# A change to a kernel

A Trainium2 kernel in Tile for eight cores. Each change is traced through the code before it is run; then its result is given, and at the end why.

## The inputs

From the reference program:

~~~python
kernel_name = 'mk_conv_preact_d2_conv_nchw192_b24503'
~~~

The reference program's inputs, by name, type and shape, before any split over the cores:

~~~text
x: bfloat16 [8, 192, 64, 64]
L0_conv_w1: bfloat16 [24, 192]
L0_conv_b1: bfloat16 [24]
L0_conv_a1: bfloat16 [1]
L0_conv_w2: bfloat16 [24, 192]
L0_conv_b2: bfloat16 [24]
L0_conv_a2: bfloat16 [1]
L0_conv_wa: bfloat16 [192, 192]
L0_conv_ba: bfloat16 [192]
L0_conv_aa: bfloat16 [1]
L1_conv_m0: bfloat16 [192, 3, 1]
L1_conv_m1: bfloat16 [192, 3, 3]
L1_conv_m2: bfloat16 [192, 3, 3]
L1_conv_m3: bfloat16 [192, 1, 3]
L1_conv_b0: bfloat16 [192, 3, 1]
L1_conv_b1: bfloat16 [192, 3, 1]
L1_conv_b2: bfloat16 [192, 3, 1]
L1_conv_b3: bfloat16 [192, 1, 1]
L1_conv_f0: bfloat16 [192, 3, 1]
L1_conv_f1: bfloat16 [192, 3, 1]
L1_conv_f2: bfloat16 [192, 3, 1]
~~~

## The kernel

This version passes the check below. Parts that the changes do not touch are left out, as marked.

~~~python
from contextlib import ExitStack
import ml_dtypes
import numpy as np
import concourse.bass as bass
from concourse import mybir
BF = mybir.dt.bfloat16
F = mybir.dt.float32
I32 = mybir.dt.int32
AF = mybir.ActivationFunctionType
ALU = mybir.AluOpType
AX = mybir.AxisListType
ENG = mybir.EngineType
NSET = 9
UNITS = [(0, k) for k in range(8)] + [(4 + i, 0) for i in range(4)] + [(t, k) for t in range(1, 4) for k in range(8)] + [(8, 7)]
NU = len(UNITS)
PACK = [(u // 3, u % 3) for u in range(33)] + [(11, 0), (11, 1), (12, 0), (12, 1)]
NPACK = 13
NDR = 6
GSC = 1.0 / (6.0 * 4096)
GN1 = (3072.0, 2560.0)
SAFE = 3600.0
def input_shard_spec():
    return {"x": (("core_a", "core_b", "hbm"), None, None, None)}
def _chan(t, r):
    c = r % 42
    if t < 4:
        return 42 * t + c
    if t < 8:
        return 168 + 6 * (t - 4) + c % 6
    return 168 + c if c < 24 else None
SEL = []
for _t in range(NSET):
    for _h in range(2):
        if any(_chan(_t, r) is not None and _chan(_t, r) // 96 == _h for r in range(42)):
            SEL.append((_t, _h))
def _consts():
    p96 = np.arange(96)
    g96 = (p96[:, None] // 6 == p96[None, :] // 6).astype(np.float32) / (6.0 * 4096)
    r = np.arange(126)
    mask = (r[:, None] % 42 == np.arange(42)[None, :]).astype(np.float32)
    big = np.zeros((128, 128 + 96 + 128 + 42 + 4 + 126 + 192), np.float32)
    big[:, 0:128] = np.eye(128, dtype=np.float32)
    big[:96, 128:224] = g96
    q = np.arange(128)
    krow = q % 32 < 24
    big[:, 224:352] = (krow[:, None] & krow[None, :] & (q[:, None] % 32 == q[None, :] % 32)) / 4096.0
    big[:126, 352:394] = mask
    for i in range(4):
        big[:, 394 + i] = (q // 32 == i) & (q % 32 < 24)
    sel = np.zeros((96, len(SEL), 126), np.float32)
    for n, (t, h) in enumerate(SEL):
        for rr in range(126):
            ch = _chan(t, rr)
            if ch is not None and ch // 96 == h:
                gbase = (ch % 96) // 6 * 6
                sel[gbase : gbase + 6, n, rr] = 1.0
    for h in range(2):
        big[:96, 524 + 96 * h : 620 + 96 * h] = g96 * GN1[h]
    big[:96, 398:524] = sel[:, 0, :] * GSC
    return big, sel.reshape(96, -1).astype(ml_dtypes.bfloat16)
def kernel(tc, ins, outs):
    nc = tc.nc
    out = outs[0]
    v, s, g, te, sy = nc.vector, nc.scalar, nc.gpsimd, nc.tensor, nc.sync
    big, sel = _consts()
    cdram = nc.inline_tensor(big, name="ktable")
    sdram = nc.inline_tensor(sel, name="kselect")
    odram = nc.inline_tensor(np.ones((1, 8192), dtype=ml_dtypes.bfloat16), name="kones")
    x = ins["x"].rearrange("b c h w -> (b c) (h w)")
    outc = out.rearrange("b c h w -> c b (h w)")
    with ExitStack() as top:
        cp = top.enter_context(tc.sbuf_pool(name="const", bufs=1))
        dp = top.enter_context(tc.tile_pool(name="dram", bufs=1, space=bass.MemoryType.DRAM))
        C = cp.tile([128, big.shape[1]], F, name="C")
        SL = cp.tile([96, len(SEL), 126], BF, name="SL")
        m3 = cp.tile([96, 2, 2, 3], BF, name="m3")
        mr = cp.tile([96, 2, 2], F, name="mr")
        wz = cp.tile([128, 512], BF, name="wz")
        v.memset(wz[:], 0.0)
        identb = cp.tile([128, 128], BF, name="identb")
        selb = cp.tile([128, 4], BF, name="selb")
        XR = cp.tile([126, 4, 4096], BF, name="XR")
        XS = cp.tile([126, 5, 512], BF, name="XS")
        x2pack = cp.tile([126, NPACK, 512], BF, name="x2pack")
        RW = cp.tile([126, NSET, 16], F, name="RW")
        WX = cp.tile([128, 2, NSET, 126], BF, name="WX")
        W1 = cp.tile([126, NSET, 126], BF, name="W1")
        W2 = cp.tile([128, NSET, 126], BF, name="W2")
        W3 = cp.tile([128, 2, NSET, 210], BF, name="W3")
        st2 = cp.tile([96, 2, 7, 6], F, name="st2")
        sa2 = cp.tile([96, 2, 2, 2], F, name="sa2")
        wk = top.enter_context(tc.sbuf_pool(name="l1w", bufs=2))
        xhs = [cp.tile([128, 512], BF, name=f"xh{i}") for i in range(3)]
        u1s = [cp.tile([128, 2, 512], BF, name=f"u1{i}") for i in range(4)]
        mv2 = cp.tile([96, 2, 2], F, name="mv2")
        me2 = cp.tile([96, 2, 2], F, name="me2")
        gm2 = cp.tile([126, NSET, 2], F, name="gm2")
        va2 = cp.tile([126, NSET], F, name="va2")
        rs2 = cp.tile([126, NSET], F, name="rs2")
        nm2 = cp.tile([126, NSET], F, name="nm2")
        sz = cp.tile([126, NSET], F, name="sz")
        bz = cp.tile([126, 2, NSET], F, name="bz")
        s.preload_act_table_set("natural_log_exp_and_others")
        x2d = dp.tile([192, 4096], BF, name="x2d")
        mhalf = cp.tile([128, NSET], F, name="mhalf")
        g.memset(mhalf[:], -0.5)
        ident = C[:, 0:128]
        g96 = C[:96, 128:224]
        kmean = C[:, 224:352]
        mask42 = C[:126, 352:394]
        with ExitStack() as att:
            ap = att.enter_context(tc.sbuf_pool(name="att", bufs=1))
            X = ap.tile([97, 2, 4096], BF, name="X")
            Q = ap.tile([128, 4096], BF, name="Q")
            K = ap.tile([128, 1024], BF, name="K")
            V = ap.tile([128, 32, 193], BF, name="V")
            def warm(dst, n):
                for _ in range(n):
                    te.matmul(dst, wz[:, 0:128], wz[:], start=True, stop=True)
            xh = x.rearrange("(h p) n -> p h n", p=96)
            w1n = ap.tile([64, 192], BF, name="w1n")
            wan = ap.tile([96, 2, 192], BF, name="wan")
            al = ap.tile([128, 3], BF, name="al")
            W = ap.tile([97, 2, 256], BF, name="W")
# ... lines 125 to 127 left out
            for k in range(4):
                eng = sy if k % 2 == 0 else s
                eng.dma_start(out=X[0:96, :, k * 1024 : (k + 1) * 1024], in_=xh[:, :, k * 1024 : (k + 1) * 1024])
            sy.dma_start(out=wan[:], in_=ins["L0_conv_wa"].rearrange("(h p) c -> p h c", p=96))
            sy.dma_start(out=C[:], in_=cdram[:, :])
            sy.dma_start(out=w1n[0:24, :], in_=ins["L0_conv_w1"][:, :])
            sy.dma_start(out=w1n[32:56, :], in_=ins["L0_conv_w2"][:, :])
            sy.dma_start(out=X[96:97, :, :].rearrange("p a b -> p (a b)"), in_=odram[:, :])
# ... lines 136 to 138 left out
            for i, nm in enumerate(("a1", "a2", "aa")):
                g.dma_start(out=al[:, i : i + 1], in_=ins["L0_conv_" + nm][:].unsqueeze(0).to_broadcast([128, 1]))
            R = ap.tile([96, 2, 43], BF, name="R")
            st1 = ap.tile([96, 2, 6, 6], F, name="st1")
            mv1 = ap.tile([96, 2, 2], F, name="mv1")
            sa1 = ap.tile([96, 3, 2], F, name="sa1")
            alf = ap.tile([128, 3], F, name="alf")
            var1 = ap.tile([96, 2], F, name="var1")
            rs1 = ap.tile([96, 2], F, name="rs1")
            nmp = ap.tile([96, 2, 2, 97], BF, name="nmp")
            nm1 = ap.tile([96, 2], F, name="nm1")
            g.memset(nmp[:], 0.0)
            NVP = 3
            sp = ap.tile([96, 2, 24], F, name="sp")
            e1 = ap.tile([96, 2, 24], F, name="e1")
            tf = ap.tile([96, 2, 9], F, name="tf")
            bb = ap.tile([96, 2, 10], F, name="bb")
            flag = ap.tile([1, 1], I32, name="flag")
            g.memset(V[:, :, 192:193], 1.0)
            sp_ = att.enter_context(tc.psum_pool(name="sps", bufs=3))
            mb = att.enter_context(tc.sbuf_pool(name="mb", bufs=2))
            with ExitStack() as pro:
                pp = pro.enter_context(tc.psum_pool(name="pro", bufs=1))
                pw = pro.enter_context(tc.sbuf_pool(name="prow", bufs=1))
                rl = pro.enter_context(tc.sbuf_pool(name="rl", bufs=3))
                jk = pw.tile([96, 1024], BF, name="jk")
                Y32 = pw.tile([128, 1024], F, name="Y32")
                Yq = pw.tile([128, 1024], BF, name="Yq")
                SQ = pw.tile([128, 2, 1024], BF, name="SQ")
                ks = pw.tile([128, 2], F, name="ks")
                km = pw.tile([128, 1], F, name="km")
                nkm = pw.tile([128, 1], F, name="nkm")
                nmx = pw.tile([128, 2], F, name="nmx")
                mx2 = pw.tile([1, 2], F, name="mx2")
                pro.enter_context(tc.manual_schedule(engines={ENG.PE, ENG.Activation, ENG.DVE, ENG.Pool}))
                scr = pp.tile([128, 512], F, name="scr", tag="scr")
                for t_ in xhs:
                    v.memset(t_[96:128], 1.0)
                warm(scr[:], 24)
                for i, (h, a, b) in enumerate(((0, 1024, 2048), (1, 1024, 2048), (1, 3584, 4096))):
                    s.activation(jk[:, 0 : b - a], X[0:96, h, a:b], AF.Identity, accum_out=sa1[:, i, 0:1])
                    s.activation(jk[:, 0 : b - a], X[0:96, h, a:b], AF.Square, accum_out=sa1[:, i, 1:2])
                for n, k in enumerate((0, 1, 4, 5, 6, 7)):
                    for h in range(2):
                        if (h, k) != (1, 7):
                            v.bn_stats(out=st1[:, h, n, :], in_=X[0:96, h, 512 * k : 512 * k + 512])
                    if k == 5:
                        v.tensor_copy(out=identb[:], in_=ident)
                        v.tensor_copy(out=selb[:], in_=C[:, 394:398])
                for h in (1, 0):
                    v.bn_aggr(out=mv1[:, h, :], in_=st1[:, h, 0 : 6 - h, :])
                v.tensor_tensor(out=var1[:], in0=mv1[:, :, 0], in1=mv1[:, :, 0], op=ALU.mult)
                v.tensor_tensor(out=mv1[:, :, 1], in0=mv1[:, :, 1], in1=var1[:], op=ALU.add)
                v.tensor_scalar(out=alf[:], in0=al[:], scalar1=-1.0, scalar2=1.0, op0=ALU.mult, op1=ALU.add)
                pts = []
                for h in range(2):
                    pt = sp_.tile([96, 256], BF, name="pt", tag="S")
                    te.transpose(pt[:, 0:64], w1n[:, 96 * h : 96 * h + 96], identb[:64, :64])
                    for n in range(2):
                        te.transpose(pt[:, 64 + 96 * n : 160 + 96 * n], wan[:, n, 96 * h : 96 * h + 96], identb[:96, :96])
                    pts.append(pt)
                warm(scr[:], 4)
                gs = pp.tile([96, 2, 2], F, name="gs", tag="small")
                te.matmul(gs[:].rearrange("p a b -> p (a b)"), g96, sa1[:, 0:2, :].rearrange("p a b -> p (a b)"), start=True, stop=False, skip_group_check=True)
                te.matmul(gs[:, 1, :], g96, sa1[:, 2, :], start=False, stop=False, skip_group_check=True)
                for h in range(2):
                    te.matmul(gs[:, h, :], C[:96, 524 + 96 * h : 620 + 96 * h], mv1[:, h, :], start=False, stop=True, skip_group_check=True)
                warm(scr[:], 7)
                v.tensor_scalar(out=nm1[:], in0=gs[:, :, 0], scalar1=-1.0, scalar2=None, op0=ALU.mult)
                v.tensor_tensor(out=var1[:], in0=nm1[:], in1=nm1[:], op=ALU.mult)
                v.tensor_tensor(out=var1[:], in0=gs[:, :, 1], in1=var1[:], op=ALU.subtract)
                v.tensor_scalar(out=var1[:], in0=var1[:], scalar1=0.0, scalar2=1e-5, op0=ALU.max, op1=ALU.add)
                g.tensor_tensor(out=rs1[:], in0=var1[:], in1=mhalf[:96, 0:2], op=ALU.pow)
                v.tensor_copy(out=nmp[:, :, 0, 96], in_=nm1[:])
                v.tensor_tensor(out=nmp[:, :, 1, 96], in0=nm1[:], in1=nmp[:, :, 0, 96], op=ALU.subtract)
                v.tensor_scalar(out=W[0:96, 0, :], in0=pts[0][:], scalar1=rs1[:, 0:1], scalar2=None, op0=ALU.mult)
                s.activation(W[0:96, 1, :], pts[1][:], AF.Identity, scale=rs1[:, 1:2])
                def qkmm(ps, d, c, h, b):
                    for a in range(4):
                        o0 = 1024 * a + 512 * b
                        te.matmul(ps[32 * a : 32 * a + 32, d, :], W[:, h, c : c + 32], X[:, h, o0 : o0 + 512], start=h == 0, stop=h == 1, skip_group_check=True)
                def qkev(ps, d, dst, **kw):
                    r = rl.tile([128, 512], F, name="r", tag="r")
                    s.activation(r[:], ps[:, d, :], AF.Relu, scale=-1.0)
                    v.scalar_tensor_tensor(out=dst, in0=r[:], scalar=alf[:, d : d + 1], in1=ps[:, d, :], op0=ALU.mult, op1=ALU.add, **kw)
                qkp = [sp_.tile([128, 2, 512], F, name="qkp", tag="S") for _ in range(2)]
                for b in range(2):
                    qkmm(qkp[b], 1, 32, 0, b)
                pbv = pp.tile([97, 256], F, name="pbv", tag="small")
                for i in range(4):
                    h, l = i // 2, i % 2
                    te.matmul(pbv[:], nmp[:, h, l, :], W[0:96, h, :], start=i == 0, stop=i == 3)
                v.tensor_copy(out=W[96:97, 1, :], in_=pbv[96:97, :])
                for b in range(2):
                    qkmm(qkp[b], 0, 0, 0, b)
                for b in range(2):
                    qkmm(qkp[b], 1, 32, 1, b)
                for b in range(2):
                    qkmm(qkp[b], 0, 0, 1, b)
                for b in range(2):
                    qkev(qkp[b], 1, Y32[:, 512 * b : 512 * b + 512], accum_out=ks[:, b : b + 1])
                for b in range(2):
                    c = slice(512 * b, 512 * b + 512)
                    qkev(qkp[b], 0, Yq[:, c])
                    if b == 0:
                        for a in range(4):
                            sy.dma_start(out=Q[32 * a : 32 * a + 32, c], in_=Yq[0:32, c])
                        pk = pp.tile([128, 2], F, name="pk", tag="small")
                        te.matmul(pk[:], kmean, ks[:], start=True, stop=True)
                        v.tensor_reduce(out=km[:], in_=pk[:], axis=AX.X, op=ALU.add)
                        v.tensor_scalar(out=nkm[:], in0=km[:], scalar1=-1.0, scalar2=None, op0=ALU.mult)
                        v.tensor_scalar(out=K[:, 0:512], in0=Y32[:, 0:512], scalar1=km[:], scalar2=None, op0=ALU.subtract)
                        s.activation(K[:, 512:1024], Y32[:, 512:1024], AF.Identity, bias=nkm[:])
                        v.tensor_tensor(out=SQ[:, 1, 0:512], in0=K[:, 0:512], in1=K[:, 0:512], op=ALU.mult)
                        s.activation(SQ[:, 1, 512:1024], K[:, 512:1024], AF.Square)
                    v.tensor_tensor(out=SQ[:, 0, c], in0=Yq[:, c], in1=Yq[:, c], op=ALU.mult)
                for b in range(4):
                    (sy if b % 2 == 0 else g).dma_start(out=Q[32 * b : 32 * b + 32, 512:1024], in_=Yq[0:32, 512:1024])
                for a in range(1, 4):
                    for b in range(4):
                        (sy if b % 2 == 0 else g).dma_start(out=Q[32 * b : 32 * b + 32, 1024 * a : 1024 * a + 1024], in_=Yq[32 * a : 32 * a + 32, :])
                def vmm(i, pool, tag):
                    pv = pool.tile([128, 2, 512], F, name="pv", tag=tag)
                    for b in range(4):
                        m = 8 * b + i
                        dst = pv[:, b // 2, 192 * (b % 2) : 192 * (b % 2) + 192]
                        for h in range(2):
                            te.matmul(dst, X[:, h, 128 * m : 128 * m + 128], W[:, h, 64:256], start=(h == 0 and b % 2 == 0), stop=h == 1, skip_group_check=True)
                    return pv
                def vout(i, pv, pool):
                    src = pv[:, :, 0:384]
                    r = pool.tile([128, 768], F, name="rv", tag="rv")
                    rv = r[:].rearrange("p (a c) -> p a c", a=2)
                    s.activation(rv, src, AF.Relu, scale=-1.0)
                    v.scalar_tensor_tensor(
                        out=V[:, 4 * i : 4 * i + 4, 0:192].rearrange("p (a b) c -> p a b c", a=2),
                        in0=rv.rearrange("p a (b c) -> p a b c", b=2), scalar=alf[:, 2:3],
                        in1=src.rearrange("p a (b c) -> p a b c", b=2), op0=ALU.mult, op1=ALU.add,
                    )
                pvs = [vmm(0, sp_, "S")]
                warm(scr[:], 2)
                pn = pp.tile([128, 2, 8, 4], F, name="pn", tag="small")
                for j in (1, 0):
                    for i in range(8):
                        te.matmul(pn[:, j, i, :], SQ[:, j, 128 * i : 128 * i + 128], selb[:], start=True, stop=True, skip_group_check=True)
                v.tensor_reduce(out=nmx[:], in_=pn[:], axis=AX.XY, op=ALU.max)
                pvs.append(vmm(1, sp_, "S"))
                vout(0, pvs[0], mb)
                pf = pp.tile([1, 2, 128], F, name="pf", tag="small")
                for n in range(2):
                    te.transpose(pf[:, n, :], nmx[:, n : n + 1], ident)
                v.tensor_reduce(out=mx2[:], in_=pf[:], axis=AX.X, op=ALU.max)
                v.tensor_scalar(out=flag[:], in0=mx2[:, 0:1], scalar1=mx2[:, 1:2], scalar2=SAFE, op0=ALU.mult, op1=ALU.is_gt)
                pvs.append(vmm(2, sp_, "S"))
                vout(1, pvs[1], mb)
                warm(scr[:], 8)
                for t_ in u1s:
                    g.memset(t_[96:128], 1.0)
                g.memset(W3[:], 0.0)
# ... lines 298 to 302 left out
            with tc.If(unsafe > 0):
                with ExitStack() as sl:
                    lp = sl.enter_context(tc.sbuf_pool(name="slow", bufs=1))
                    lq = sl.enter_context(tc.psum_pool(name="slowp", bufs=1))
                    Km = lp.tile([128, 4, 1024], BF, name="Km")
                    mcol = lp.tile([128, 1], F, name="mcol")
                    hb = lp.tile([128, 2], BF, name="hb")
                    Z = lp.tile([128, 128], BF, name="Z")
                    m8 = lp.tile([128, 8], F, name="m8")
                    for a in range(4):
                        v.tensor_scalar(out=Km[:, a, :], in0=K[:], scalar1=C[:, 394 + a : 395 + a], scalar2=None, op0=ALU.mult)
                    v.memset(Z[:], 0.0)
                    zr = Z[:].rearrange("p (a b) -> p a b", a=4)
                    with tc.For_i(0, 32) as i:
                        cols = bass.ds(i * 128, 128)
                        for j in range(8):
                            ps = lq.tile([128, 512], F, name="ps", tag=f"ps{j % 2}")
                            te.matmul(ps[:], Q[:, cols], Km[:, j // 2, 512 * (j % 2) : 512 * (j % 2) + 512], start=True, stop=True)
                            v.tensor_reduce(out=m8[:, j : j + 1], in_=ps[:], axis=AX.X, op=ALU.max)
                        v.tensor_reduce(out=mcol[:], in_=m8[:], axis=AX.X, op=ALU.max, negate=True)
                        v.tensor_copy(out=hb[:, 0:1], in_=mcol[:])
                        v.tensor_tensor(out=hb[:, 1:2], in0=mcol[:], in1=hb[:, 0:1], op=ALU.subtract)
                        v.tensor_copy(out=zr[:, :, 24:26], in_=hb[:].unsqueeze(1).to_broadcast([128, 4, 2]))
                        pt = lq.tile([128, 128], F, name="pt", tag="ps0")
                        te.matmul(pt[:], Z[:], identb[:], start=True, stop=True)
                        v.tensor_tensor(out=Q[:, cols], in0=pt[:], in1=Q[:, cols], op=ALU.add)
            with ExitStack() as loop:
                accp = loop.enter_context(tc.psum_pool(name="accp", bufs=1))
                pbuf = loop.enter_context(tc.sbuf_pool(name="pbuf", bufs=6))
                nbatch = 64
                Pt = {}
                acc = {}
                ON = {}
                def qk(b):
                    nb = b // 8
                    St = [sp_.tile([128, 2, 512], F, name="S", tag="S") for _ in range(2)]
                    for i in range(4):
                        te.matmul(
                            St[i // 2][:, i % 2, :],
                            K[32 * i : 32 * i + 32, 128 * (b % 8) : 128 * (b % 8) + 128],
                            Q[32 * i : 32 * i + 32, 512 * nb : 512 * nb + 512],
                            start=True, stop=True,
                        )
                    for i in range(2):
                        P = pbuf.tile([128, 2, 512], BF, name="P", tag="P")
                        s.activation(P[:], St[i][:], AF.Exp)
                        Pt[b, i] = P
                def pvm(b):
                    nb, m0 = b // 8, (b % 8) * 4
                    if m0 == 0:
                        acc[nb] = [accp.tile([128, 512], F, name=f"acc{i}", tag=f"acc{i}") for i in range(2)]
                        ON[nb] = mb.tile([128, 4, 192], BF, name="on")
                    for pr in range(2):
                        for i in range(4):
                            m = m0 + i
                            for n in range(2):
                                te.matmul(
                                    acc[nb][pr][:, 193 * n : 193 * n + 193],
                                    Pt[b, i // 2][:, i % 2, 256 * pr + 128 * n : 256 * pr + 128 * n + 128],
# ... lines 362 to 364 left out
                        if b % 8 == 7:
                            rec = mb.tile([128, 2], F, name="rec", tag=f"rec{pr}")
# ... lines 367 to 373 left out
                def tr(nb, prs=(0, 1)):
                    T = sp_.tile([128, 2, 512], F, name="T", tag="S")
# ... lines 376 to 387 left out
                    for h in range(2):
                        v.scalar_tensor_tensor(out=sls[h], in0=T[0:96, h, c0:c1], scalar=1.0, in1=sls[h], op0=ALU.mult, op1=ALU.add, accum_out=sa2[:, h, prs[0], 0:1])
                        jk2 = mb.tile([96, 256], BF, name="jk2")
                        s.activation(jk2[:], sls[h], AF.Square, accum_out=sa2[:, h, prs[0], 1:2])
                def spread(nb):
                    cols = slice(512 * nb, 512 * nb + 512)
                    sy.dma_start(out=x2d[:, cols].rearrange("(h p) n -> p h n", p=96), in_=X[0:96, :, cols])
                    for j in range(3):
                        sy.dma_start(out=XR[42 * j : 42 * j + 42, :, cols], in_=x2d[0:168, cols].rearrange("(t p) n -> p t n", p=42))
                        if nb < 7:
                            r0 = 42 * j + 6 * nb
                            sy.dma_start(out=XS[r0 : r0 + 6, 0:4, :], in_=x2d[168:192, cols].rearrange("(t p) n -> p t n", p=6))
                        else:
                            sy.dma_start(out=XS[42 * j : 42 * j + 24, 4, :], in_=x2d[168:192, cols])
                TB = ap.tile([96, 2, 3, 16], F, name="TB")
                BT = ap.tile([96, 2, 10], F, name="BT")
                BH = ap.tile([96, 2, 20], BF, name="BH")
                tab = dp.tile([192, 3, 16], F, name="tab")
                btab = dp.tile([20, 192], BF, name="btab")
                def pload():
                    col = 0
                    with nc.allow_non_contiguous_dma(reason="small parameter rows"):
                        for nm, wd in (("m0", 3), ("m1", 9), ("m2", 9), ("m3", 3), ("f0", 3), ("f1", 3), ("f2", 3), ("b0", 3), ("b1", 3), ("b2", 3), ("b3", 1)):
                            sy.dma_start(out=R[:, :, col : col + wd], in_=ins["L1_conv_" + nm].rearrange("(h p) a b -> p h (a b)", p=96))
                            col += wd
                    sy.dma_start(out=SL[:].rearrange("p a b -> p (a b)"), in_=sdram[:, :])
                def trans():
                    v.scalar_tensor_tensor(out=e1[:], in0=R[:, :, 0:24], scalar=-1.0, in1=R[:, :, 0:24], op0=ALU.mult, op1=ALU.min)
                    v.tensor_scalar(out=tf[:], in0=R[:, :, 24:33], scalar1=40.0, scalar2=-40.0, op0=ALU.min, op1=ALU.max)
                    s.activation(e1[:], e1[:], AF.Exp)
                    s.activation(tf[:], tf[:], AF.Exp, scale=2.0)
                    s.activation(e1[:], e1[:], AF.Ln, bias=1.0)
                def params():
# ... lines 421 to 425 left out
                    tmp = ap.tile([96, 2, 3, 3], F, name="tmp")
                    r3 = ap.tile([96, 2, 3], F, name="r3")
                    r1 = ap.tile([96, 2, 1], F, name="r1")
                    s0 = sp[:, :, 0:3]
                    b0, b1, b2, b3 = bb[:, :, 0:3], bb[:, :, 3:6], bb[:, :, 6:9], bb[:, :, 9:10]
                    def tt(o_, a, b, op):
                        v.tensor_tensor(out=o_, in0=a, in1=b, op=op)
                    bc = lambda a: a.unsqueeze(1).to_broadcast([96, 3, 3])
                    bj = lambda a: a.unsqueeze(2).to_broadcast([96, 3, 3])
                    for h in range(2):
# ... lines 436 to 445 left out
                        v.tensor_scalar(out=BT[:, h, 0:3], in0=r3[:, h], scalar1=-0.5, scalar2=None, op0=ALU.mult)
                        v.tensor_scalar(out=BT[:, h, 3:6], in0=r3[:, h], scalar1=0.5, scalar2=None, op0=ALU.mult)
                        tt(u_, M1, bc(b0[:, h]), ALU.mult)
                        v.tensor_reduce(out=r3[:, h], in_=u_, axis=AX.X, op=ALU.add)
                        tt(t_[:, :, 14], r3[:, h], b1[:, h], ALU.add)
                        tt(u_, M2, bc(t_[:, :, 14]), ALU.mult)
                        v.tensor_reduce(out=r3[:, h], in_=u_, axis=AX.X, op=ALU.add)
                        tt(BT[:, h, 6:9], r3[:, h], b2[:, h], ALU.add)
                        v.tensor_copy(out=t_[:, :, 15], in_=tf[:, h, 3:6])
                        tt(u_, M2t, bc(M3), ALU.mult)
                        v.tensor_reduce(out=t_[:, :, 9], in_=u_, axis=AX.X, op=ALU.add)
                        tt(t_[:, :, 10], M3, tf[:, h, 6:9], ALU.mult)
                        tt(r3[:, h], M3, BT[:, h, 6:9], ALU.mult)
                        v.tensor_reduce(out=r1[:, h], in_=r3[:, h], axis=AX.X, op=ALU.add)
                        tt(BT[:, h, 9:10], r1[:, h], b3[:, h], ALU.add)
                        v.tensor_copy(out=t_[:, :, 11], in_=s0[:, h])
                        v.scalar_tensor_tensor(out=t_[:, :, 12], in0=s0[:, h], scalar=-0.5, in1=b0[:, h], op0=ALU.mult, op1=ALU.add)
                        v.scalar_tensor_tensor(out=t_[:, :, 13], in0=s0[:, h], scalar=0.5, in1=b0[:, h], op0=ALU.mult, op1=ALU.add)
                    v.tensor_copy(out=BH[:, :, 0:10], in_=BT[:])
                    v.tensor_tensor(out=BH[:, :, 10:20], in0=BT[:], in1=BH[:, :, 0:10], op=ALU.subtract)
                    sy.dma_start(out=tab[:].rearrange("(h p) i c -> p h i c", p=96), in_=TB[:])
                    for j in range(3):
# ... lines 468 to 474 left out
                def biases():
                    T = sp_.tile([20, 2, 1024], BF, name="TB2", tag="S")
                    for h in range(2):
                        te.transpose(T[:, h, 0:96], BH[:, h, :], identb[:96, :96])
                    bs = ap.tile([20, 2, 96], BF, name="bs")
                    v.tensor_copy(out=bs[:], in_=T[:, :, 0:96])
                    sy.dma_start(out=btab[:, :], in_=bs[:].rearrange("p a b -> p (a b)"))
                    bv = btab[:, :].rearrange("(l k) c -> l k c", l=2)
                    with nc.allow_non_contiguous_dma(reason="small bias rows"):
                        for k in range(10):
                            if k < 6:
                                dst, c0 = WX[126:128, k // 3], 42 * (k % 3)
                            elif k < 9:
                                dst, c0 = W2[126:128], 42 * (k - 6)
                            else:
                                dst, c0 = W3[126:128, 0], 84
                            sy.dma_start(out=dst[:, 0:4, c0 : c0 + 42], in_=bv[:, k, 0:168].rearrange("l (t c) -> l t c", t=4))
                            for i in range(4):
                                sy.dma_start(
                                    out=dst[:, 4 + i, c0 : c0 + 42].rearrange("l (k c) -> l k c", k=7),
                                    in_=bv[:, k, 168 + 6 * i : 174 + 6 * i].unsqueeze(1).to_broadcast([2, 7, 6]),
                                )
                            sy.dma_start(out=dst[:, 8, c0 : c0 + 24], in_=bv[:, k, 168:192])
                def weights():
                    mk = mask42.unsqueeze(1).to_broadcast([126, NSET, 42])
                    col = lambda c: RW[:, :, c : c + 1].to_broadcast([126, NSET, 42])
                    for i in range(3):
                        c0 = 42 * i
                        for sd in range(2):
                            g.tensor_tensor(out=WX[0:126, sd, :, c0 : c0 + 42], in0=mk, in1=col(i), op=ALU.mult)
                        g.tensor_tensor(out=W1[:, :, c0 : c0 + 42], in0=mk, in1=col(3 + i), op=ALU.mult)
                        g.tensor_tensor(out=W2[0:126, :, c0 : c0 + 42], in0=mk, in1=col(6 + i), op=ALU.mult)
                    for i in range(2):
                        g.tensor_tensor(out=W3[0:126, i, :, 84:126], in0=mk, in1=col(9 + i), op=ALU.mult)
                with tc.manual_schedule(engines={ENG.PE, ENG.Activation, ENG.DVE, ENG.Pool}):
                    LAG = 1
                    for b in range(nbatch + LAG):
                        if b == 0:
                            vout(2, pvs[2], mb)
                        if b < nbatch:
                            qk(b)
                        if b + NVP < 8:
                            vout(b + NVP, vmm(b + NVP, sp_, "S"), mb)
                        if b == 3:
                            pload()
# ... lines 520 to 543 left out
                    scr = sp_.tile([128, 2, 512], F, name="scr", tag="S")
                    warm(scr[:, 0, :], 7)
                    spread(7)
        with ExitStack() as l1:
            wf = l1.enter_context(tc.sbuf_pool(name="l1f", bufs=2))
            p1 = l1.enter_context(tc.psum_pool(name="p1", bufs=2))
            p2 = l1.enter_context(tc.psum_pool(name="p2", bufs=1))
            p3 = l1.enter_context(tc.psum_pool(name="p3", bufs=1))
            def gn2mm0():
                gs2 = p2.tile([126, 2], F, name="gs2", tag="P2")
                te.matmul(gs2[:], C[:96, 398:524], me2[:, 0, :], start=True, stop=True)
                v.tensor_copy(out=gm2[:, 0, :], in_=gs2[:])
            def gn2split():
                v.tensor_copy(out=m3[:, :, :, 0], in_=me2[:])
                v.tensor_tensor(out=mr[:], in0=me2[:], in1=m3[:, :, :, 0], op=ALU.subtract)
                v.tensor_copy(out=m3[:, :, :, 1], in_=mr[:])
                v.tensor_tensor(out=m3[:, :, :, 2], in0=mr[:], in1=m3[:, :, :, 1], op=ALU.subtract)
            def gn2mm():
                gs2 = p3.tile([126, NSET, 6], F, name="gs2", tag="P3")
                for n, (t, h) in enumerate(SEL):
                    if t > 0:
                        same = [i for i, (t_, _) in enumerate(SEL) if t_ == t]
                        te.matmul(gs2[:, t, :], SL[:, n, :], m3[:, h].rearrange("p a b -> p (a b)"), start=n == same[0], stop=n == same[-1], skip_group_check=True)
                v.tensor_reduce(out=gm2[:, 1:NSET, :], in_=gs2[:, 1:NSET, :].rearrange("p t (a b) -> p t a b", a=2), axis=AX.X, op=ALU.add)
                v.tensor_scalar(out=gm2[:, 1:NSET, :], in0=gm2[:, 1:NSET, :], scalar1=GSC, scalar2=None, op0=ALU.mult)
            def gn2(a, b):
                v.tensor_tensor(out=va2[:, a:b], in0=gm2[:, a:b, 0], in1=gm2[:, a:b, 0], op=ALU.mult)
                v.tensor_tensor(out=va2[:, a:b], in0=gm2[:, a:b, 1], in1=va2[:, a:b], op=ALU.subtract)
                v.tensor_scalar(out=va2[:, a:b], in0=va2[:, a:b], scalar1=0.0, scalar2=1e-5, op0=ALU.max, op1=ALU.add)
                g.tensor_tensor(out=rs2[:, a:b], in0=va2[:, a:b], in1=mhalf[:126, a:b], op=ALU.pow)
            def gn2b(a, b):
                v.scalar_tensor_tensor(out=nm2[:, a:b], in0=gm2[:, a:b, 0], scalar=-1.0, in1=rs2[:, a:b], op0=ALU.mult, op1=ALU.mult)
                v.tensor_tensor(out=sz[:, a:b], in0=RW[:, a:b, 11], in1=rs2[:, a:b], op=ALU.mult)
                for i in range(2):
                    v.tensor_tensor(out=bz[:, i, a:b], in0=RW[:, a:b, 11], in1=nm2[:, a:b], op=ALU.mult)
                for i in range(2):
                    v.tensor_tensor(out=bz[:, i, a:b], in0=bz[:, i, a:b], in1=RW[:, a:b, 12 + i], op=ALU.add)
# ... lines 581 to 591 left out
            recv = [
                dp.tile([8, 126, 512], BF, name=f"recv{p}") if p < NDR else wf.tile([126, 8, 512], BF, name=f"recv{p}", bufs=1)
# ... lines 594 to 597 left out
            def f0(u):
                t, k = UNITS[u]
                xs = XR[:, t, 512 * k : 512 * k + 512] if t < 4 else XS[:, t - 4, :]
                z = wk.tile([126, 2, 512], F, name="z", tag="z")
                for i in range(2):
                    e = v if u <= 1 and i == 1 else g
                    e.tensor_scalar(out=z[:, i, :], in0=xs, scalar1=sz[:, t : t + 1], scalar2=bz[:, i, t : t + 1], op0=ALU.mult, op1=ALU.add)
                v.tensor_scalar(out=xhs[u % 3][0:126, :], in0=xs, scalar1=rs2[:, t : t + 1], scalar2=nm2[:, t : t + 1], op0=ALU.mult, op1=ALU.add)
                ZZ[u] = z
            def f1(u):
                t = UNITS[u][0]
                T0[u] = wk.tile([126, 2, 512], BF, name="T0", tag="T0")
                s.activation(T0[u][:], ZZ[u][:], AF.Tanh)
                P1[u] = p1.tile([126, 2, 512], F, name="P1", tag="P1")
                for i in range(2):
                    te.matmul(P1[u][:, i, :], WX[:, i, t, :], xhs[u % 3][:], start=True, stop=False)
                for i in range(2):
                    te.matmul(P1[u][:, i, :], W1[:, t, :], T0[u][:, i, :], start=False, stop=True)
            def f2a(u):
                t = UNITS[u][0]
                T1[u] = wk.tile([126, 2, 512], BF, name="T1", tag="T1")
                s.activation(T1[u][:], P1[u][:], AF.Tanh, bias=RW[:, t, 14:15])
            def f2b(u):
                t = UNITS[u][0]
                v.scalar_tensor_tensor(out=u1s[u % 4][0:126], in0=T1[u][:], scalar=RW[:, t, 15:16], in1=P1[u][:], op0=ALU.mult, op1=ALU.add)
                P2[u] = p2.tile([126, 2, 512], F, name="P2", tag="P2")
                for i in range(2):
                    te.matmul(P2[u][:, i, :], W2[:, t, :], u1s[u % 4][:, i, :], start=True, stop=True)
            def f3a(u):
                T2[u] = wk.tile([126, 2, 512], BF, name="T2", tag="T2")
                s.activation(T2[u][:], P2[u][:], AF.Tanh)
            def f3u(u):
                t = UNITS[u][0]
                p, a = PACK[u]
                if a == 0:
                    pool, tag = (p1, "P1") if p == NPACK - 1 else (p3, "P3")
                    P3[p] = pool.tile([126, 2, 512], F, name="P3", tag=tag)
                c0 = 84 - 42 * a
                for i in range(2):
                    te.matmul(P3[p][:, i, :], W3[:, 0, t, c0 : c0 + 126], u1s[u % 4][:, i, :], start=a == 0, stop=False, skip_group_check=True)
            def f3b(u):
                t = UNITS[u][0]
                p, a = PACK[u]
                if u != NU - 2:
                    f3u(u)
                last = bool(packed(u))
                c0 = 84 - 42 * a
                for i in range(2):
                    te.matmul(P3[p][:, i, :], W3[0:126, 1, t, c0 : c0 + 126], T2[u][:, i, :], start=False, stop=last, skip_group_check=True)
            def packed(u):
                return [PACK[u][0]] if 0 <= u < NU and (u == NU - 1 or PACK[u + 1][0] != PACK[u][0]) else []
            def rows(p):
                return {NPACK - 1: 66, NPACK - 2: 84}.get(p, 126)
            def f4a(p):
                n = rows(p)
                ps = P3[p]
                lo = wf.tile([126, 512], F, name="lo", tag="lo")
                su = wf.tile([126, 2, 512], F, name="su", tag="su")
                if p == NPACK - 1:
                    s.copy(out=lo[:n], in_=ps[:n, 0, :])
                else:
                    v.tensor_copy(out=lo[:n], in_=ps[:n, 0, :])
                v.scalar_tensor_tensor(out=su[:n, 0, :], in0=ps[:n, 1, :], scalar=-1.0, in1=lo[:n], op0=ALU.mult, op1=ALU.min)
                v.scalar_tensor_tensor(out=su[:n, 1, :], in0=lo[:n], scalar=-1.0, in1=ps[:n, 1, :], op0=ALU.mult, op1=ALU.min)
                FF[p] = su
            def f4s(p):
                n = rows(p)
                sg = wf.tile([126, 2, 512], F, name="sg", tag="sg")
                d = wf.tile([126, 512], F, name="d", tag="d")
                s.activation(sg[:n], FF[p][:n], AF.Sigmoid)
                FF[p] = sg, d
                if p < NPACK - 2:
                    f4d(p)
            def f4d(p):
                n = rows(p)
                sg, d = FF[p]
                e = v if p >= NPACK - 2 else g
                e.tensor_tensor(out=d[:n], in0=sg[:n, 1, :], in1=sg[:n, 0, :], op=ALU.subtract)
                FF[p] = d
            def f4b(p):
# ... lines 678 to 680 left out
                o = wf.tile([126, 512], BF, name="o", tag="o")
# ... lines 682 to 705 left out
            with tc.manual_schedule(engines={ENG.PE, ENG.Activation, ENG.DVE}):
                scr = p1.tile([128, 2, 512], F, name="scr", tag="P1")
# ... lines 708 to 755 left out
~~~

## The check

Each version is built for the chip and then run in the instruction-level simulator with its race detector on. The run must end, and the outputs must be finite and agree with the reference within bounds. A version can fail by a data race, a semaphore race, a deadlock, NaN or inf, wrong values, a read of memory that it has not written, or a refusal by the build. The simulator fills memory that was never written with NaN and refuses most reads of bytes that still belong to an earlier tile. Tile gives a tile its slot at its first write; tiles of one tag take their slots in the order in which the code first writes them, while other ready work may be reordered; a deadlock over slots is found when the kernel is built.

## Change 1, to the kernel above

~~~diff
--- before.py
+++ after.py
@@ -65,6 +65,7 @@
     big, sel = _consts()
     cdram = nc.inline_tensor(big, name="ktable")
     sdram = nc.inline_tensor(sel, name="kselect")
+    idram = nc.inline_tensor(big[:, np.r_[0:128, 394:398]].astype(ml_dtypes.bfloat16), name="kident")
     odram = nc.inline_tensor(np.ones((1, 8192), dtype=ml_dtypes.bfloat16), name="kones")
     x = ins["x"].rearrange("b c h w -> (b c) (h w)")
     outc = out.rearrange("b c h w -> c b (h w)")
@@ -77,8 +78,8 @@
         mr = cp.tile([96, 2, 2], F, name="mr")
         wz = cp.tile([128, 512], BF, name="wz")
         v.memset(wz[:], 0.0)
-        identb = cp.tile([128, 128], BF, name="identb")
-        selb = cp.tile([128, 4], BF, name="selb")
+        IB = cp.tile([128, 132], BF, name="IB")
+        identb, selb = IB[:, 0:128], IB[:, 128:132]
         XR = cp.tile([126, 4, 4096], BF, name="XR")
         XS = cp.tile([126, 5, 512], BF, name="XS")
         x2pack = cp.tile([126, NPACK, 512], BF, name="x2pack")
@@ -129,7 +130,8 @@
                 eng = sy if k % 2 == 0 else s
                 eng.dma_start(out=X[0:96, :, k * 1024 : (k + 1) * 1024], in_=xh[:, :, k * 1024 : (k + 1) * 1024])
             sy.dma_start(out=wan[:], in_=ins["L0_conv_wa"].rearrange("(h p) c -> p h c", p=96))
-            sy.dma_start(out=C[:], in_=cdram[:, :])
+            sy.dma_start(out=IB[:], in_=idram[:, :])
+            s.dma_start(out=C[:], in_=cdram[:, :])
             sy.dma_start(out=w1n[0:24, :], in_=ins["L0_conv_w1"][:, :])
             sy.dma_start(out=w1n[32:56, :], in_=ins["L0_conv_w2"][:, :])
             sy.dma_start(out=X[96:97, :, :].rearrange("p a b -> p (a b)"), in_=odram[:, :])
@@ -148,7 +150,7 @@
             nmp = ap.tile([96, 2, 2, 97], BF, name="nmp")
             nm1 = ap.tile([96, 2], F, name="nm1")
             g.memset(nmp[:], 0.0)
-            NVP = 3
+            NVP = 4
             sp = ap.tile([96, 2, 24], F, name="sp")
             e1 = ap.tile([96, 2, 24], F, name="e1")
             tf = ap.tile([96, 2, 9], F, name="tf")
@@ -160,7 +162,7 @@
             with ExitStack() as pro:
                 pp = pro.enter_context(tc.psum_pool(name="pro", bufs=1))
                 pw = pro.enter_context(tc.sbuf_pool(name="prow", bufs=1))
-                rl = pro.enter_context(tc.sbuf_pool(name="rl", bufs=3))
+                rl = pro.enter_context(tc.sbuf_pool(name="rl", bufs=1))
                 jk = pw.tile([96, 1024], BF, name="jk")
                 Y32 = pw.tile([128, 1024], F, name="Y32")
                 Yq = pw.tile([128, 1024], BF, name="Yq")
@@ -182,14 +184,11 @@
                     for h in range(2):
                         if (h, k) != (1, 7):
                             v.bn_stats(out=st1[:, h, n, :], in_=X[0:96, h, 512 * k : 512 * k + 512])
-                    if k == 5:
-                        v.tensor_copy(out=identb[:], in_=ident)
-                        v.tensor_copy(out=selb[:], in_=C[:, 394:398])
                 for h in (1, 0):
                     v.bn_aggr(out=mv1[:, h, :], in_=st1[:, h, 0 : 6 - h, :])
                 v.tensor_tensor(out=var1[:], in0=mv1[:, :, 0], in1=mv1[:, :, 0], op=ALU.mult)
                 v.tensor_tensor(out=mv1[:, :, 1], in0=mv1[:, :, 1], in1=var1[:], op=ALU.add)
-                v.tensor_scalar(out=alf[:], in0=al[:], scalar1=-1.0, scalar2=1.0, op0=ALU.mult, op1=ALU.add)
+                g.tensor_scalar(out=alf[:], in0=al[:], scalar1=-1.0, scalar2=1.0, op0=ALU.mult, op1=ALU.add)
                 pts = []
                 for h in range(2):
                     pt = sp_.tile([96, 256], BF, name="pt", tag="S")
@@ -197,10 +196,11 @@
                     for n in range(2):
                         te.transpose(pt[:, 64 + 96 * n : 160 + 96 * n], wan[:, n, 96 * h : 96 * h + 96], identb[:96, :96])
                     pts.append(pt)
-                warm(scr[:], 4)
+                warm(scr[:], 6)
                 gs = pp.tile([96, 2, 2], F, name="gs", tag="small")
                 te.matmul(gs[:].rearrange("p a b -> p (a b)"), g96, sa1[:, 0:2, :].rearrange("p a b -> p (a b)"), start=True, stop=False, skip_group_check=True)
                 te.matmul(gs[:, 1, :], g96, sa1[:, 2, :], start=False, stop=False, skip_group_check=True)
+                warm(scr[:], 2)
                 for h in range(2):
                     te.matmul(gs[:, h, :], C[:96, 524 + 96 * h : 620 + 96 * h], mv1[:, h, :], start=False, stop=True, skip_group_check=True)
                 warm(scr[:], 7)
@@ -217,46 +217,6 @@
                     for a in range(4):
                         o0 = 1024 * a + 512 * b
                         te.matmul(ps[32 * a : 32 * a + 32, d, :], W[:, h, c : c + 32], X[:, h, o0 : o0 + 512], start=h == 0, stop=h == 1, skip_group_check=True)
-                def qkev(ps, d, dst, **kw):
-                    r = rl.tile([128, 512], F, name="r", tag="r")
-                    s.activation(r[:], ps[:, d, :], AF.Relu, scale=-1.0)
-                    v.scalar_tensor_tensor(out=dst, in0=r[:], scalar=alf[:, d : d + 1], in1=ps[:, d, :], op0=ALU.mult, op1=ALU.add, **kw)
-                qkp = [sp_.tile([128, 2, 512], F, name="qkp", tag="S") for _ in range(2)]
-                for b in range(2):
-                    qkmm(qkp[b], 1, 32, 0, b)
-                pbv = pp.tile([97, 256], F, name="pbv", tag="small")
-                for i in range(4):
-                    h, l = i // 2, i % 2
-                    te.matmul(pbv[:], nmp[:, h, l, :], W[0:96, h, :], start=i == 0, stop=i == 3)
-                v.tensor_copy(out=W[96:97, 1, :], in_=pbv[96:97, :])
-                for b in range(2):
-                    qkmm(qkp[b], 0, 0, 0, b)
-                for b in range(2):
-                    qkmm(qkp[b], 1, 32, 1, b)
-                for b in range(2):
-                    qkmm(qkp[b], 0, 0, 1, b)
-                for b in range(2):
-                    qkev(qkp[b], 1, Y32[:, 512 * b : 512 * b + 512], accum_out=ks[:, b : b + 1])
-                for b in range(2):
-                    c = slice(512 * b, 512 * b + 512)
-                    qkev(qkp[b], 0, Yq[:, c])
-                    if b == 0:
-                        for a in range(4):
-                            sy.dma_start(out=Q[32 * a : 32 * a + 32, c], in_=Yq[0:32, c])
-                        pk = pp.tile([128, 2], F, name="pk", tag="small")
-                        te.matmul(pk[:], kmean, ks[:], start=True, stop=True)
-                        v.tensor_reduce(out=km[:], in_=pk[:], axis=AX.X, op=ALU.add)
-                        v.tensor_scalar(out=nkm[:], in0=km[:], scalar1=-1.0, scalar2=None, op0=ALU.mult)
-                        v.tensor_scalar(out=K[:, 0:512], in0=Y32[:, 0:512], scalar1=km[:], scalar2=None, op0=ALU.subtract)
-                        s.activation(K[:, 512:1024], Y32[:, 512:1024], AF.Identity, bias=nkm[:])
-                        v.tensor_tensor(out=SQ[:, 1, 0:512], in0=K[:, 0:512], in1=K[:, 0:512], op=ALU.mult)
-                        s.activation(SQ[:, 1, 512:1024], K[:, 512:1024], AF.Square)
-                    v.tensor_tensor(out=SQ[:, 0, c], in0=Yq[:, c], in1=Yq[:, c], op=ALU.mult)
-                for b in range(4):
-                    (sy if b % 2 == 0 else g).dma_start(out=Q[32 * b : 32 * b + 32, 512:1024], in_=Yq[0:32, 512:1024])
-                for a in range(1, 4):
-                    for b in range(4):
-                        (sy if b % 2 == 0 else g).dma_start(out=Q[32 * b : 32 * b + 32, 1024 * a : 1024 * a + 1024], in_=Yq[32 * a : 32 * a + 32, :])
                 def vmm(i, pool, tag):
                     pv = pool.tile([128, 2, 512], F, name="pv", tag=tag)
                     for b in range(4):
@@ -275,23 +235,80 @@
                         in0=rv.rearrange("p a (b c) -> p a b c", b=2), scalar=alf[:, 2:3],
                         in1=src.rearrange("p a (b c) -> p a b c", b=2), op0=ALU.mult, op1=ALU.add,
                     )
+                US = {}
+                def vst(i, pv):
+                    src = pv[:, :, 0:384]
+                    US[i] = [mb.tile([128, 768], F, name="us", tag=f"us{n}", bufs=3) for n in range(2)]
+                    s.activation(US[i][0][:].rearrange("p (a c) -> p a c", a=2), src, AF.Relu, scale=-1.0)
+                    s.copy(out=US[i][1][:].rearrange("p (a c) -> p a c", a=2), in_=src)
+                def vfin(i):
+                    r, u = US[i]
+                    v.scalar_tensor_tensor(
+                        out=V[:, 4 * i : 4 * i + 4, 0:192], in0=r[:].rearrange("p (a c) -> p a c", a=4), scalar=alf[:, 2:3],
+                        in1=u[:].rearrange("p (a c) -> p a c", a=4), op0=ALU.mult, op1=ALU.add,
+                    )
+                rr = [[rl.tile([128, 512], F, name="r", tag=f"r{b}{d}") for d in range(2)] for b in range(2)]
+                def qkrelu(b, d):
+                    s.activation(rr[b][d][:], qkp[b][:, d, :], AF.Relu, scale=-1.0)
+                def qkstt(b, d, dst, **kw):
+                    v.scalar_tensor_tensor(out=dst, in0=rr[b][d][:], scalar=alf[:, d : d + 1], in1=qkp[b][:, d, :], op0=ALU.mult, op1=ALU.add, **kw)
+                qkp = [sp_.tile([128, 2, 512], F, name="qkp", tag="S") for _ in range(2)]
+                pbv = pp.tile([97, 256], F, name="pbv", tag="small")
+                for i in range(4):
+                    h, l = i // 2, i % 2
+                    te.matmul(pbv[:], nmp[:, h, l, :], W[0:96, h, :], start=i == 0, stop=i == 3)
+                v.tensor_copy(out=W[96:97, 1, 0:64], in_=pbv[96:97, 0:64])
+                v.tensor_copy(out=W[96:97, 1, 64:256], in_=pbv[96:97, 64:256])
+                for d in (1, 0):
+                    for b in range(2):
+                        qkmm(qkp[b], d, 32 * d, 0, b)
+                for d in (1, 0):
+                    for b in range(2):
+                        qkmm(qkp[b], d, 32 * d, 1, b)
+                for b in range(2):
+                    qkrelu(b, 1)
+                    qkstt(b, 1, Y32[:, 512 * b : 512 * b + 512], accum_out=ks[:, b : b + 1])
+                for b in range(2):
+                    qkrelu(b, 0)
+                ch = [slice(512 * b, 512 * b + 512) for b in range(2)]
+                qkstt(0, 0, Yq[:, ch[0]])
+                for a in range(4):
+                    sy.dma_start(out=Q[32 * a : 32 * a + 32, ch[0]], in_=Yq[0:32, ch[0]])
+                g.tensor_tensor(out=SQ[:, 0, ch[0]], in0=Yq[:, ch[0]], in1=Yq[:, ch[0]], op=ALU.mult)
                 pvs = [vmm(0, sp_, "S")]
                 warm(scr[:], 2)
+                pk = pp.tile([128, 2], F, name="pk", tag="small")
+                te.matmul(pk[:], kmean, ks[:], start=True, stop=True)
+                v.tensor_reduce(out=km[:], in_=pk[:], axis=AX.X, op=ALU.add)
+                v.tensor_scalar(out=nkm[:], in0=km[:], scalar1=-1.0, scalar2=None, op0=ALU.mult)
+                s.activation(SQ[:, 1, :], Y32[:], AF.Square, bias=nkm[:])
+                v.tensor_scalar(out=K[:], in0=Y32[:], scalar1=km[:], scalar2=None, op0=ALU.subtract)
+                qkstt(1, 0, Yq[:, ch[1]])
+                v.tensor_tensor(out=SQ[:, 0, ch[1]], in0=Yq[:, ch[1]], in1=Yq[:, ch[1]], op=ALU.mult)
+                for b in range(4):
+                    (sy if b % 2 == 0 else g).dma_start(out=Q[32 * b : 32 * b + 32, ch[1]], in_=Yq[0:32, ch[1]])
+                for a in range(1, 4):
+                    for b in range(4):
+                        (sy if b % 2 == 0 else g).dma_start(out=Q[32 * b : 32 * b + 32, 1024 * a : 1024 * a + 1024], in_=Yq[32 * a : 32 * a + 32, :])
+                pvs.append(vmm(1, sp_, "S"))
                 pn = pp.tile([128, 2, 8, 4], F, name="pn", tag="small")
                 for j in (1, 0):
                     for i in range(8):
                         te.matmul(pn[:, j, i, :], SQ[:, j, 128 * i : 128 * i + 128], selb[:], start=True, stop=True, skip_group_check=True)
                 v.tensor_reduce(out=nmx[:], in_=pn[:], axis=AX.XY, op=ALU.max)
-                pvs.append(vmm(1, sp_, "S"))
-                vout(0, pvs[0], mb)
                 pf = pp.tile([1, 2, 128], F, name="pf", tag="small")
                 for n in range(2):
                     te.transpose(pf[:, n, :], nmx[:, n : n + 1], ident)
                 v.tensor_reduce(out=mx2[:], in_=pf[:], axis=AX.X, op=ALU.max)
                 v.tensor_scalar(out=flag[:], in0=mx2[:, 0:1], scalar1=mx2[:, 1:2], scalar2=SAFE, op0=ALU.mult, op1=ALU.is_gt)
+                vout(0, pvs[0], mb)
                 pvs.append(vmm(2, sp_, "S"))
-                vout(1, pvs[1], mb)
-                warm(scr[:], 8)
+                vst(1, pvs[1])
+                vst(2, pvs[2])
+                vfin(1)
+                pvs.append(vmm(3, sp_, "S"))
+                vst(3, pvs[3])
+                warm(scr[:], 4)
                 for t_ in u1s:
                     g.memset(t_[96:128], 1.0)
                 g.memset(W3[:], 0.0)
@@ -509,8 +526,6 @@
                 with tc.manual_schedule(engines={ENG.PE, ENG.Activation, ENG.DVE, ENG.Pool}):
                     LAG = 1
                     for b in range(nbatch + LAG):
-                        if b == 0:
-                            vout(2, pvs[2], mb)
                         if b < nbatch:
                             qk(b)
                         if b + NVP < 8:
~~~

### Trace

1. Hunks, in order.
   - Adds `idram`, a bf16 inline table of `big` columns 0:128 and 394:398.
   - Replaces `identb` and `selb` by views of one tile `IB`.
   - Loads `IB` on `sy` and moves the load of `C` to `s`.
   - `NVP` goes from 3 to 4.
   - Pool `rl` goes to bufs=1, with four tags `r00` to `r11`.
   - Drops the two DVE copies into `identb` and `selb`; `alf` moves to GpSimd.
   - Changes the `warm` counts around `gs`.
   - Rewrites the Q/K evacuation and adds `vst`/`vfin` with `mb` tags `us0` and `us1`, bufs=3.
   - Reorders `pk`, `pn`, `pf` and the `vmm` calls; adds `pvs.append(vmm(3, sp_, "S"))`.
   - Removes `vout(2, pvs[2], mb)` at `b == 0` of the attention loop.

2. `IB`. `big[:, np.r_[0:128, 394:398]]` is 128 by 132, matching `IB`. The entries are 0 and 1, exact in bf16. `identb[:64, :64]`, `identb[:96, :96]` and `selb[:]` slice the view; `identb` in `biases` and in the slow branch keeps its name. The only writer is `sy.dma_start(out=IB[:], in_=idram[:, :])`, traced before the transposes, so Tile places the wait. `C` is still loaded before its readers `g96`, `kmean` and `ident`. Sound.

3. `g.tensor_scalar(out=alf[:], in0=al[:] ...)` reads and writes SBUF only, which the GpSimd rule requires. The same holds for `g.tensor_tensor(out=SQ[:, 0, ch[0]] ...)` on `Yq`. Neither touches PSUM.

4. `gs` accumulation. The first matmul starts the bank, the second adds to `gs[:, 1, :]`, and the last two add per h. The inserted `warm(scr[:], 2)` writes `scr`, a different tag and so a different bank. Its `start=True` clears only its own 2 KiB bank, as the Trainium skill's PSUM page states for a zero region, so the bits of `gs` survive.

5. `qkp`. Do the start flags destroy a neighbour? `qkp[b]` is [128, 2, 512] F, two banks, with d choosing the bank and a choosing the quadrant. Each (d, a) pair gets one start at h=0 and one add at h=1. No two open groups share a bank and quadrant.

   The bias row is written by the two copies `W[96:97, 1, 0:64]` and `W[96:97, 1, 64:256]` before any h=1 matmul. Together they cover 0:256. Who writes row 96 for h=0 lies in lines 125 to 127 or nearby, unprinted; the diff does not touch them.

6. Slots of tag `S`, three of two banks each, in first-write order: pt0, pt1, qkp0, qkp1, pv0, pv1, pv2, pv3. Can PE wait on something behind itself?
   - qkp1 waits for the DVE scale into `W[0:96, 0, :]`, and pv0 for the ScalarE scale of `pts[1]`; both precede.
   - pv1 waits for `qkstt(0, 0, ...)`, which needs only earlier matmuls.
   - pv2 waits for `qkstt(1, 0, ...)`. On DVE that sits behind the `km` reduce, whose `pk` matmul is before pv1 on PE.
   - pv3 waits at most for `vout(0, ...)`, placed behind the `pf` reduce and `flag`; the `pf` transposes precede pv2 on PE.
   - The first two `S` tiles of `qk(0)` take two of the slots of pv0, pv1 and pv2, freed by `vout(0, ...)`, `vst(1)` and `vst(2)`.

   No cycle among these.

7. Tag `small`, one bank: gs, pbv, pk, pn, pf. Each predecessor's DVE reads are in code before the successor's first write: `nm1`/`var1`, the two `W` copies, `km`, `nmx`. PSUM stays at 6 banks plus `scr` and `small`, 8 in all.

8. Statistics. `ks` has columns 0 and 1 filled by `qkstt(b, 1, ...)` before `pk`. `SQ[:, 1, :]` is now the square of `Y32 + nkm` in one ScalarE pass, the same quantity as K squared up to bf16 rounding. `SQ[:, 0]` is filled by halves `ch[0]` and `ch[1]` before `pn`. `K[:]` gets all 1024 columns from DVE. `Q`: `ch[0]` for a=0..3 plus `ch[1]` cover 0:1024, and a=1..3 cover the rest. Nothing missing here.

9. Space. `us0` and `us1` add 2 × 3 × 3072 = 18432 bytes per partition; `rl` goes from 6144 to 8192. Printed tiles sum roughly to 87 KB (const), 20 KB (`wk`), 44 KB (`att`), 29 KB (`mb`) and 20 KB (prologue), about 200 thousand bytes against roughly 213 thousand usable. Unprinted tiles would need about 11 KB to overflow. No finding rests on this.

10. V, by group. `V[:, 4*i : 4*i + 4, 0:192]` must be written for i = 0..7.
    - i=0: `vout(0, pvs[0], mb)`.
    - i=1: `vst(1, pvs[1])`, then `vfin(1)`.
    - i=2: `vst(2, pvs[2])` fills `US[2]`; no printed `vfin(2)`.
    - i=3: `vst(3, pvs[3])` fills `US[3]`; no printed `vfin(3)`.
    - The loop's `if b + NVP < 8` with NVP=4 gives i = 4, 5, 6, 7 at b = 0, 1, 2, 3; at b=4 it stops.

    `vst` writes only `us` tiles; the V write is in `vfin`.

11. Could the missing calls be in left-out lines? `vfin` and `US` are names born in this diff, and lines left out are untouched by it, so none can call them. The hunk offsets agree: the big hunk ends at +17, and the loop hunk is `-509 +526`, also +17, leaving no hidden insertion. The removed `if b == 0: vout(2, ...)` was group 2's only V write, and group 3 formerly came from `b + NVP` at b=0. Both writers are gone.

12. What do those bytes hold? `g.memset(V[:, :, 192:193], 1.0)` writes only column 192. `V` is allocated in `ap` with bufs=1, above pools that stay open, so no earlier tile held the bytes. Blocks 8 to 15, columns 0:192, are therefore never written. `pvm` is partly left out, but it accumulates 193-wide outputs over `m = m0 + i`, with `m0 = (b % 8) * 4`, into `acc`; its stationary operand is `Pt`, so its 193-wide moving operand is evidently V's block m. Block 8 comes at b=2, pvm's third batch, on every schedule.

13. Weighing. Slots, banks, operands and the new Q/K path hold up on the printed lines. One fault is certain: groups 2 and 3 of V are staged and never finished, so the PV matmuls at b=2 and b=3 would read unwritten SBUF. The NaN fill would then spread through `acc` to every output row, but the unwritten read itself comes before that. The forecast is a failure by reading memory that was never written, with NaN as its visible consequence.

Verdict before the run: it reads memory that it has not written, or goes out of bounds (chance of passing: 3 in 100).

### Result

The version read memory that it had not written, or went out of bounds.

~~~text
concourse.bass_interp.WorkerFailure: Worker process crashed during simulation: 1 (exit code 1), 2 (exit code 1), 3 (exit code 1), 4 (exit code 1), 5 (exit code 1), 6 (exit code 1), 7 (exit code 1), 8 (exit code 1)
Worker 1 raised RuntimeError: Attempt to read data for sbuf tensor V_144 (id: 41) accessed memory that's partially uninitialized
(The other workers' errors are in this exception's `raised`, and on stderr.)
~~~

## Trying a fix

Step 10 found this fault: the message's tensor `V` (`V_144`) is partially uninitialized because groups 2 and 3 get `vst` but no `vfin`. A repair must finish both before `pvm` reads block 8. The loop's `b == 0`, where `vout(2, ...)` stood, keeps them deferred out of the prologue.

~~~diff
--- before.py
+++ after.py
@@ -527,4 +527,7 @@
                     LAG = 1
                     for b in range(nbatch + LAG):
+                        if b == 0:
+                            vfin(2)
+                            vfin(3)
                         if b < nbatch:
                             qk(b)
~~~

Groups 0 to 7 of `V` then each have one writer. `vfin` takes no new tile, so space and slots stay as they were, and three `us` buffers per tag hold groups 1, 2 and 3 until read. Both calls wait only on earlier ScalarE work, so no cycle appears. What remains is a second fault in the reordered prologue or its numerics that the unwritten read hid, which seems unlikely. Chance of passing: 88 in 100.

The patched version passed the check.

The run confirms that the patched version passes the check; it was not run on a chip. The patch cures the fault and keeps the deferral. The forecast's "must finish both before `pvm` reads block 8" is too strict for group 3: its first block is 12, read at b = 3, so only group 2 has to be finished before block 8. `vfin(2)` could also follow `vfin(1)` in the prologue, untested. The forecast's "wait only on earlier ScalarE work" is too narrow: `vfin` also reads `alf`, now written by GpSimd. That `pvm` reads block 8 of `V` rests on partly left-out lines.

## Why change 1 failed

The deciding rule is the check's: bytes that were never written may as a rule not be read. Before the change, `vout(2, pvs[2], mb)` at b == 0 and, with `NVP = 3`, the loop's `vout` for group 3 at b = 0 wrote these blocks of V.

A chip would be harmed: by the code, the values of a quarter of the keys never reach V, so the products would use leftover SBUF bytes (not run).

The trace in hindsight. The forecast was right. Step 10 decided it by listing the writer of each V group, and step 11 shut out a hidden call: the hunk offsets recount to +17 on both sides. Step 12's block range and b = 2 also recount correctly.

Step 12 took V as the moving operand of the PV matmul from a partly left-out line, and said so with "evidently"; the message supports it. Step 5 left the bias row for h=0 open because its writer is not printed.

The patched version keeps the slots, the space and the new Q/K path and passes, so step 6's slot question, step 9's open sum and step 5's open row hid no second fault that the check reports. Step 13's spread of NaN to every output row was not seen, since the simulator stopped at the read.

To carry over. When a change splits a producer into a staging call and a finishing call and also shifts a loop's starting index, list for every index which call writes the final tile, and check that each staged index is finished before the first read.
